# A change to a kernel

A Trainium2 kernel in raw Bass. Each change is traced through the code before it is run; then its result is given, and at the end why.

## The inputs

From the reference program:

~~~python
kernel_name = 'mk_vit_tower_postln_d1_tok_img1024_r4_1ee1a2'
~~~

The reference program's inputs, by name, type and shape:

~~~text
x: float32 [64, 3, 96, 96]
L0_tok_W: float32 [256, 768]
L0_tok_b: float32 [256]
L0_tok_cls_token: float32 [1, 1, 256]
L0_tok_pos_enc: float32 [1, 37, 256]
L0_attn_W_in: float32 [1024, 256]
L0_attn_conv_w: float32 [512, 1, 4]
L0_attn_conv_b: float32 [512]
L0_attn_W_x: float32 [33, 512]
L0_attn_W_dt: float32 [512, 1]
L0_attn_b_dt: float32 [512]
L0_attn_A_log: float32 [512, 16]
L0_attn_D_param: float32 [512]
L0_attn_W_out: float32 [256, 512]
L0_ffn_gate_w: float32 [32, 256]
L0_ffn_expert_gate: float32 [32, 128, 256]
L0_ffn_expert_up: float32 [32, 128, 256]
L0_ffn_expert_down: float32 [32, 256, 128]
L0_ffn_shared_gate_w: float32 [128, 256]
L0_ffn_shared_up_w: float32 [128, 256]
L0_ffn_shared_down_w: float32 [256, 128]
~~~

## The kernel

This version passes the check below. Parts that the changes do not touch are left out, as marked.

~~~python
from contextlib import ExitStack
import concourse.bass as bass
from concourse import mybir
F32 = mybir.dt.float32
BF16 = mybir.dt.bfloat16
I32 = mybir.dt.int32
U32 = mybir.dt.uint32
ALU = mybir.AluOpType
ACT = mybir.ActivationFunctionType
AX = mybir.AxisListType
P = 128
IMAGES, CHANNELS, SIDE, PATCH = 64, 3, 96, 16
GRID = SIDE // PATCH
PATCHES = GRID * GRID
TOKENS = PATCHES + 1
ROWS_ALL = IMAGES * TOKENS
FEATS = CHANNELS * PATCH * PATCH
DM, DI, STATES, TAPS = 256, 512, 16, 4
EXPERTS, TOPK, GROUPS, TOPG, HID = 32, 8, 8, 4, 128
PER_GROUP = EXPERTS // GROUPS
TI = 6
TILES = -(-IMAGES // TI)
N = TI * TOKENS
HALF = N // 2
NP = TI * PATCHES
KF, KM, KI = FEATS // P, DM // P, DI // P
FIRST_IMAGES = IMAGES - (TILES - 1) * TI
ROWS = 2 * STATES
SPLIT = 3 * ROWS
SPLITS = 4
BLOCKS = (ROWS_ALL * TOPK + EXPERTS * (P - 1)) // P
ROW = DM + EXPERTS
EW = 3 * DM
# ... lines 34 to 44 stand in the diff
AHEAD = XG - 3
AT_BASE, AT_ADD, AT_STATS, AT_SHIFT, AT_OUT, AT_SEND = -1, 5, 17, 23, 24, 28
LAST_ROWS = tuple((b, TOPK - 1 - j) for j in range(3) for b in range(2)) + tuple((b, k) for b in range(2) for k in (4, 3, 2, 1, 0))
LAST_HALF = 11
LOGITS = 2 * N
# ... lines 50 to 53 left out
def width(t):
    return TOKENS * images(t)
def half(t):
    return width(t) // 2
def row0(t):
    return 0 if t == 0 else FIRST_IMAGES * TOKENS + N * (t - 1)
def scatter_rows(t):
    return -(-half(t) // 16) * 16
def blocks_by(t):
    return ((row0(t) + width(t)) * TOPK + EXPERTS * (P - 1)) // P
def pieces_of(t):
    cut = half(t) // 16 * 16
    return (0, cut), (cut, half(t))
def token_rows(rows, t):
    return rows[row0(t):row0(t) + width(t), :].rearrange("(b p) d -> p b d", b=2)
# ... lines 69 to 75 stand in the diff
        def ps(name):
            return ctx.enter_context(nc.psum_tensor(name, [P, 512], F32))
        def sem(name):
            return ctx.enter_context(nc.semaphore(name))
        arena = sb("arena", [P, ARENA])
        taken = [0]
        def carve(n):
            taken[0] += n
            return arena[:, taken[0] - n:taken[0]]
        tokw = carve(KF * DM).rearrange("p (k d) -> p k d", k=KF)
        patches = carve(KF * NP)
        inw_x = carve(KM * DI).rearrange("p (k d) -> p k d", k=KM)
        diag_w = carve(KI * TAPS * P).rearrange("p (c a d) -> p c a d", c=KI, a=TAPS)
        x_d = carve(2 * N)
        xw = carve(KI * SPLIT).rearrange("p (c a r) -> p c a r", c=KI, a=3)
        dtw = carve(KI * P).rearrange("p (c d) -> p c d", c=KI)
        logs, soft, small, series = (carve(KI * N) for _ in range(4))
        x2 = [carve(KI * N) for _ in range(2)]
        delta_odd, du_odd = carve(KI * N), carve(KI * N)
        assert taken[0] <= ARENA - 10 * KI * N and ARENA - 10 * KI * N >= EARLY_EXPERTS * EW
        taken[0] = ARENA - 10 * KI * N
        at_drive = taken[0]
# ... lines 98 to 104 stand in the diff
        inw_z = sb("inw_z", [P, KM, DI])
        outw = sb("outw", [P, KI, DM])
        gatew = sb("gatew", [P, KM, EXPERTS])
        sharedw = sb("sharedw", [P, EW])
# ... lines 109 to 120 left out
        before = sb("before", [P, P])
# ... lines 122 to 124 left out
        sel = sb("sel", [SPLIT, ROWS, P], BF16)
        bias_rows = sb("bias_rows", [SPLIT, DI], BF16)
        bias_mid = sb("bias_mid", [SPLIT, DI], BF16)
        one_rows = sb("one_rows", [SPLIT, N], BF16)
# ... lines 129 to 132 left out
        mixer_own = sb("mixer_own", [P, 5, KI * N])
        z_raw, z2, gated, delta_even, du_even = (mixer_own[:, n] for n in range(5))
        delta, du = [delta_even, delta_odd], [du_even, du_odd]
        bc_rows = [sb(f"bc_rows{q}", [SPLIT, N], BF16) for q in range(2)]
        rest = sb("rest", [SPLIT, N])
# ... lines 138 to 196 left out
        assert XG * ROW + YS * DM <= 5 * KI * N
        xt = [sb(f"xt{q}", [P, DM]) for q in range(2)]
        silu_g = [sb(f"silu_g{q}", [P, HID]) for q in range(2)]
# ... lines 200 to 205 stand in the diff
        D = [ps("D0"), ps("D1")]
        F = ps("F")
        K = ps("K")
        PX, PG, PH, PY = Y, BC, D, [F, K]
        def pair(bank, t):
            return bank[:, 0:2 * width(t)].rearrange("p (c n) -> p c n", c=2)
# ... lines 212 to 241 left out
        bc_split = sem("bc_split")
        dt_taken = sem("dt_taken")
        soft_exp = sem("soft_exp")
        small_done = sem("small_done")
        series_done = sem("series_done")
        product_done = sem("product_done")
        soft_ln = sem("soft_ln")
        soft_sum = sem("soft_sum")
# ... lines 250 to 256 stand in the diff
        scan_done = sem("scan_done")
        read_done = sem("read_done")
# ... lines 259 to 278 left out
        winv_done = sem("winv_done")
# ... lines 280 to 299 left out
        scattered_last = [sem(f"scattered_last{k}") for k in range(TOPK)]
        expert_done = sem("expert_done")
# ... lines 302 to 308 stand in the diff
        gu_done = sem("gu_done")
        g_silu = sem("g_silu")
# ... lines 311 to 328 left out
        CONV_LOADS = [(inw_x, w_in_x), (convw[:], conv_w),
                      (bias, conv_b.broadcast_to([SPLIT, DI]))]
        MIXER_LOADS = [(inw_z[:], w_in_z), (alog[:], a_log), (xw_raw[:], w_x), (dpar[:], d_par), (dt_scale[:], w_dt),
                       (dt_bias[:], b_dt)]
        LATER_LOADS = [(outw[:], w_out), (gatew[:], gate_w), (sharedw[:], shared)]
# ... lines 334 to 338 left out
        FILLS = 6
        def by_pool(g):
            return g % STATES not in OWN
        def pooled(g):
            return sum(by_pool(n) for n in range(g))
        def scattered_by(t):
            return 16 * 16 * (t // 2 + 1)
        def refine(pool, h, step, done, ready):
            nc.gpsimd.tensor_scalar(var_eps[0:h], mv[0:h, :, 1], EPS, None, ALU.add).then_inc(step, 1)
            nc.gpsimd.tensor_scalar(shift[0:h], mv[0:h, :, 0], -1.0, None, ALU.mult).then_inc(step, 1)
# ... lines 349 to 351 left out
            nc.gpsimd.tensor_tensor(shift[0:h], shift[0:h], rstd[0:h], ALU.mult).then_inc(ready, 1)
# ... lines 353 to 358 left out
        def _(sp):
            sp.dma_start(tokw, w_tok).then_inc(tokw_in, 16)
            sp.dma_start(cut_patches(patches, 0), x[0][:, :, 0:PATCHES * images(0)]).then_inc(patches_in, 16)
            for to, of in EMBED_LOADS:
                sp.dma_start(to, of).then_inc(embed_in, 16)
            for to, of in CONV_LOADS:
                sp.dma_start(to, of).then_inc(conv_in, 16)
            for to, of in MIXER_LOADS:
                sp.dma_start(to, of).then_inc(mixer_in, 16)
            for to, of in LATER_LOADS:
                sp.dma_start(to, of).then_inc(later_in, 16)
            def load_patches(n):
                sp.wait_ge(tok_done, KM * n)
                sp.dma_start(cut_patches(patches, n), x[n]).then_inc(patches_in, 16)
            def send_base(t):
                sp.wait_ge(base_done, t + 1)
                for lo, hi in pieces_of(t):
                    sp.dma_start(token_rows(bases, t)[lo:hi], base[lo:hi]).then_inc(base_sent, 16)
            load_patches(1)
            load_patches(2)
            sp.wait_ge(filler_step, 1)
            whole = BLOCKS // FILLS
            for f in range(FILLS):
                lo, hi = f * whole, BLOCKS if f == FILLS - 1 else (f + 1) * whole
                sp.dma_start(pool_rows[lo * P:hi * P, :].rearrange("(b p) d -> p b d", p=P),
                             filler[:, None, :].broadcast_to([P, hi - lo, ROW])).then_inc(filled, 16)
# ... lines 385 to 389 left out
            sp.wait_ge(x_added, TILES)
            sp.wait_ge(du_done, TILES)
# ... lines 392 to 398 stand in the diff
                if t == 0:
                    sp.wait_ge(base_sent, 32 * TILES)
                if t >= TOT:
                    sp.wait_ge(out_sent[t % TOT], 32 * (t // TOT))
                for lo, hi in pieces_of(t):
                    sp.dma_start(total[t % TOT][lo:hi], token_rows(bases, t)[lo:hi]).then_inc(base_in[t % TOT], 16)
            def send(t):
                sp.wait_ge(out_done, 2 * t + 2)
                for lo, hi in pieces_of(t):
                    sp.dma_start(token_rows(out, t)[lo:hi], total[t % TOT][lo:hi]).then_inc(out_sent[t % TOT], 16)
            for b in range(BLOCKS + XG):
                if b >= XG:
                    sp.wait_ge(ys_done, b - XG + 1)
                    sp.dma_start(y_rows[(b - XG) * P:(b - XG + 1) * P, :], ys[(b - XG) % YS]).then_inc(written[(b - XG) % YS], 16)
                if b < TOPK:
                    sp.wait_ge(scattered_last[TOPK - 1 - b], 32)
                if b == TOPK:
                    send_base(TILES - 1)
                if b < BLOCKS:
                    sp.dma_start(xg[b % XG], pool_rows[b * P:(b + 1) * P, :]).then_inc(block_in[b % XG], 16)
# ... lines 419 to 427 left out
            for b in range(2):
                sp.wait_ge(out_done, 2 * last + b + 1)
                for lo, hi in pieces_of(last):
                    sp.dma_start(token_rows(out, last)[lo:hi, b], total[last % TOT][lo:hi, b]).then_inc(out_sent[last % TOT], 16)
            for q in range(YS):
                sp.wait_ge(written[q], 16 * ((BLOCKS - 1 - q) // YS + 1))
            for q in range(TOT):
                sp.wait_ge(out_sent[q], 32 * ((TILES - 1 - q) // TOT + 1 + (q == last % TOT)))
        @block.gpsimd
        def _(pool):
# ... lines 438 to 474 left out
            def allocation(t):
# ... lines 476 to 496 left out
                in_turn(nc.gpsimd.tensor_scalar(full_rows[:], had[:], float(P), None, ALU.mult))
# ... lines 498 to 500 left out
                in_turn(nc.gpsimd.tensor_tensor(in_old[0:h], in_old[0:h], both(off_diff, h), ALU.mult))
                in_turn(nc.gpsimd.tensor_tensor(slot1[0:h], rank[0:h], both(new_off, h), ALU.add))
                in_turn(nc.gpsimd.tensor_tensor(slot1[0:h], slot1[0:h], in_old[0:h], ALU.add))
                nc.gpsimd.tensor_tensor(slot1[0:h], slot1[0:h], chosen[0:h], ALU.mult).then_inc(slots_done, 1)
                assert done[0] == ALLOC * (t + 1)
                yield
            def close(t):
# ... lines 508 to 514 left out
                in_turn(nc.gpsimd.tensor_tensor(opened[:], opened[:], off_diff[:], ALU.mult))
# ... lines 516 to 525 left out
            def scatter(t, b, k, landed):
                q, r = t % 2, scatter_rows(t)
                nc.gpsimd.indirect_dma_start(
# ... lines 529 to 542 stand in the diff
                pool.wait_ge(soft_sum, n + 1)
                nc.gpsimd.tensor_tensor(cut(small, n), cut(small, n), cut(series, n), ALU.mult).then_inc(product_done, 1)
            def refine_mixed(t):
# ... lines 546 to 549 left out
            def pieces(i, s):
                t, n = i - 1, i + 1
                back, mix, front = i >= 1, 0 <= i < TILES, n < TILES
                first, second = ALLOCATE if front else ALLOCATE_LAST
                if back and mix and s == first:
                    allocating[0] = allocation(t)
                if back and mix and s in (first, second):
                    next(allocating[0])
                if i >= 2 and mix:
                    of = SCATTERS if front else SCATTERS_LAST
                    for at in range(sum(of[:s]), sum(of[:s + 1])):
                        if at == 0:
                            rows_ready(i - 2)
                        scatter(i - 2, at // TOPK, at % TOPK, scattered[i % 2])
                if back and front and s == 15:
                    close(t)
            allocating = [None]
            for i in range(-1, TILES):
                for s in range(STATES):
                    g = STATES * i + s
                    if i >= 1 and s == 5:
# ... lines 571 to 579 stand in the diff
                    pool.wait_ge(last_eps, 1)
                    nc.gpsimd.tensor_tensor(rstd[0:HALF], var_eps[0:HALF], minus_half[0:HALF], ALU.pow).then_inc(last_root, 1)
                scatter(TILES - 2, at // TOPK, at % TOPK, scattered[(TILES - 2) % 2])
# ... lines 583 to 586 left out
            def gather(t, k, b, landed):
                r = scatter_rows(t)
                nc.gpsimd.indirect_dma_start(
                    out=gat[0:r, k, b, :], out_offset=None, in_=y_rows[0:(blocks_by(t) - k) * P, :],
# ... lines 591 to 621 left out
        def _(pe):
            pe.wait_ge(tokw_in, 16)
            def project_patches(n, m):
# ... lines 625 to 629 left out
                for k in range(KF):
                    mm = nc.tensor.matmul(F[:, m * np_:(m + 1) * np_], tokw[:, k, m * P:(m + 1) * P],
                                          cut_patches(patches, n)[:, k, :], start=(k == 0), stop=(k == KF - 1))
                mm.then_inc(tok_done, 1)
            def project_x(n, b):
# ... lines 635 to 641 left out
                for c in range(2):
                    for k in range(KM):
                        at = 2 * b + c
                        mm = nc.tensor.matmul(F[:, c * w:(c + 1) * w].rearrange("p (a t) -> p a t", t=TOKENS), inw_x[:, k, at * P:(at + 1) * P],
                                              h0[n % 3][:, k, 0:images(n), :], start=(k == 0), stop=(k == KM - 1))
                mm.then_inc(x_d_done, 1)
# ... lines 648 to 663 left out
            def project_dt(n):
# ... lines 665 to 667 left out
                w = width(n)
                for c in range(KI):
                    mm = nc.tensor.matmul(F[:, 0:w], dtw[:, c, :], cut(x2[n % 2], n)[:, c, :], start=(c == 0), stop=(c == KI - 1))
                mm.then_inc(dt_done, 1)
            def project_bc(n):
                if n > 1:
                    pe.wait_ge(base_done, n - 1)
                w = width(n)
                for c in range(KI):
                    mm = nc.tensor.matmul(K[0:SPLIT, N:N + w], xw[:, c].rearrange("p a b -> p (a b)"), cut(x2[n % 2], n)[:, c, :],
                                          start=(c == 0), stop=(c == KI - 1))
                mm.then_inc(rows_done, 1)
            def project_z(n, b):
                if b == 1:
                    pe.wait_ge(z_taken, 2 * n + 1)
                else:
# ... lines 684 to 687 left out
                    pe.wait_ge(bc_split, SPLITS * n + 2)
                w = width(n)
                for c in range(2):
                    for k in range(KM):
                        at = 2 * b + c
                        mm = nc.tensor.matmul(K[:, c * w:(c + 1) * w].rearrange("p (a t) -> p a t", t=TOKENS),
                                              inw_z[:, k, at * P:(at + 1) * P], h0[n % 3][:, k, 0:images(n), :],
# ... lines 695 to 714 stand in the diff
                for c in range(KI):
                    mm = nc.tensor.matmul(Y[c // 2][:, (c % 2) * w:(c % 2 + 1) * w], diag_d[:, c, :], cut(x2[i % 2], i)[:, c, :],
                                          start=False, stop=False, skip_group_check=True)
                mm.then_inc(x_added, 1)
            def add_up(g):
                i, s = divmod(g, STATES)
                if s == 0 and i > 0:
                    pe.wait_ge(gated_done, 2 * i)
                pe.wait_ge(read_done, g + 1)
                w = 2 * width(i)
                for j in range(2):
                    mm = nc.tensor.matmul(Y[j][:, 0:w], ident[:], read[g % 3][:, j * w:(j + 1) * w], start=(s == 0),
                                          stop=(s == STATES - 1), skip_group_check=True)
                mm.then_inc(y_added, 1)
            def add_tokens(t):
# ... lines 730 to 734 left out
                for b in range(2):
                    for m in range(KM):
                        nc.tensor.matmul(K[0:h, b * DM + m * P:b * DM + (m + 1) * P],
                                         h0[t % 3][:, m, b * a:(b + 1) * a, :].rearrange("p a t -> p (a t)"), ident[:],
                                         start=True, stop=False, skip_group_check=True)
            def project_out(t, b):
                h = half(t)
                to = K[0:h, b * DM:(b + 1) * DM]
# ... lines 743 to 746 left out
                for c in range(KI):
                    mm = nc.tensor.matmul(to, cut(gated, t)[:, c, b * h:(b + 1) * h], outw[:, c, :], start=False, stop=(c == KI - 1),
                                          skip_group_check=True)
                mm.then_inc(mixed, 1)
            def turn_h1(t):
                h, w = half(t), width(t)
                pe.wait_ge(h1_done, t + 1)
                for b in range(2):
                    for m in range(KM):
                        mm = nc.tensor.transpose(K[:, m * w + b * h:m * w + (b + 1) * h], hrow[t % 2][0:h, b, m * P:(m + 1) * P],
                                                 ident[0:h, 0:h])
                mm.then_inc(h1t_done, 1)
            def route(t):
                h = half(t)
                pe.wait_ge(h1t_copied, t + 1)
                for b in range(2):
                    for k in range(KM):
                        mm = nc.tensor.matmul(K[0:h, LOGITS + b * EXPERTS:LOGITS + (b + 1) * EXPERTS], cut(h1t, t, KM)[:, k, b * h:(b + 1) * h],
                                              gatew[:, k, :], start=(k == 0), stop=(k == KM - 1))
                mm.then_inc(logits_done, 1)
            def shared_gate_up(t):
# ... lines 768 to 770 left out
                for g in range(2):
                    for k in range(KM):
                        mm = nc.tensor.matmul(K[:, g * w:(g + 1) * w], sharedw[:, k * DM + g * P:k * DM + (g + 1) * P],
                                              cut(h1t, t, KM)[:, k, :], start=(k == 0), stop=(k == KM - 1))
                mm.then_inc(shared_gu, 1)
            def shared_down(t):
                h = half(t)
                pe.wait_ge(shared_hid, t + 1)
                for b in range(2):
                    mm = nc.tensor.matmul(K[0:h, b * DM:(b + 1) * DM], hid_s[:, b * h:(b + 1) * h], sharedw[:, 2 * DM:3 * DM],
                                          start=True, stop=True)
                mm.then_inc(shared_out, 1)
# ... lines 783 to 797 left out
            def pieces(i, s):
                t, n = i - 1, i + 1
                back, mix, front = i >= 1, 0 <= i < TILES, n < TILES
                if front and s == 0:
                    convolve(n, 1)
                if i == TILES - 1 and s == 2:
                    add_x(i)
                if back and s == 0:
                    add_tokens(t)
                if back and s in (2, 3):
                    project_out(t, s - 2)
                if front and s == 4:
                    project_x(n, 1)
                if front and s == 6:
                    convolve(n, 2)
                if back and s == 6:
                    turn_h1(t)
                if back and s == 7:
                    route(t)
                    if mix:
                        shared_gate_up(t)
                if front and s == 8:
                    convolve(n, 3)
                if back and not mix and s == 8:
                    shared_gate_up(t)
                if back and mix and s == 9:
                    shared_down(t)
                if front and s == 10:
                    project_dt(n)
                if back and s == (10 if mix else 11):
                    rank_chosen(t)
                if front and s == 10:
                    project_bc(n)
                if front and s in (12, 14):
                    project_z(n, (s - 12) // 2)
                if i + 2 < TILES:
                    if s in (11, 13):
                        project_patches(i + 2, (s - 11) // 2)
                    if s == 14:
                        project_x(i + 2, 0)
                    if s == 15:
                        convolve(i + 2, 0)
                if 0 <= i < TILES - 1 and s == 13:
                    add_x(i)
# ... lines 842 to 844 left out
            project_x(0, 0)
            convolve(0, 0)
# ... lines 847 to 869 stand in the diff
                                      skip_runtime_bounds_check_because="an expert's number, 0 to 31, times its weights' size")
            def turn_x(b):
                pe.wait_ge(block_in[b % XG], 16 * (b // XG + 1))
                for k in range(KM):
                    mm = nc.tensor.transpose(PX[b % 2][:, k * P:(k + 1) * P], xg[b % XG][:, k * P:(k + 1) * P], ident[:])
                mm.then_inc(xt_done, 1)
            def gate_up(b, weights):
                pe.wait_ge(xt_copied, b + 1)
                for k in range(KM):
                    mm = nc.tensor.matmul(PG[b % 2][:, 0:DM], xt[b % 2][:, k * P:(k + 1) * P], weights[k], start=(k == 0),
                                          stop=(k == KM - 1))
                mm.then_inc(gu_done, 1)
# ... lines 882 to 892 left out
            for b in range(BLOCKS + 3):
                if b < BLOCKS:
                    turn_x(b)
                if 0 <= b - 1 < BLOCKS:
                    gate_up(b - 1, [arena[:, bass.ds(at[b - 1] + k * DM, DM)] for k in range(KM)])
# ... lines 898 to 904 left out
        def _(act):
            nc.scalar.preload_act_table_set("natural_log_exp_and_others")
            act.wait_ge(pick_step, 2)
            nc.scalar.activation(sel[:], pick[:, :, None].broadcast_to([SPLIT, ROWS, P]), ACT.Copy).then_inc(sel_done, 1)
# ... lines 909 to 912 left out
            def copy_x_d(n, b):
# ... lines 914 to 916 left out
                nc.scalar.activation(x_d[:, 0:2 * width(n)], F[:, 0:2 * width(n)], ACT.Copy).then_inc(x_d_copied, 1)
            def take_conv(n):
                act.wait_ge(conv_done, KI * n + 2)
                if n > 1:
                    act.wait_ge(x_added, n - 1)
                    act.wait_ge(du_done, n - 1)
                nc.scalar.activation(cut(x2[n % 2], n)[:, 0:2, :], pair(F, n), ACT.Copy).then_inc(conv_taken, 1)
# ... lines 924 to 928 left out
            def take_z(n, b):
# ... lines 930 to 932 left out
                nc.scalar.activation(cut(z_raw, n)[:, 2 * b:2 * b + 2, :], pair(K, n), ACT.Copy).then_inc(z_taken, 1)
# ... lines 934 to 938 left out
            def take_dt(n, c):
                if c == 0:
                    act.wait_ge(dt_done, n + 1)
                    if n > 0:
                        act.wait_ge(du_done, n)
                nc.scalar.activation(cut(soft, n)[:, c, :], F[:, 0:width(n)], ACT.Abs, scale=dt_scale[:, c:c + 1], bias=dt_bias[:, c:c + 1])
                last = nc.scalar.activation(cut(delta[n % 2], n)[:, c, :], F[:, 0:width(n)], ACT.Relu, scale=dt_scale[:, c:c + 1],
# ... lines 946 to 948 left out
            def split(n, part):
                w, at, rows = width(n), SPLITS * n, bc_rows[n % 2]
# ... lines 951 to 962 stand in the diff
            def softplus_series(n):
                act.wait_ge(small_done, n + 1)
                nc.scalar.activation(cut(series, n), cut(small, n), ACT.Identity, scale=-0.5, bias=one_col[:]).then_inc(series_done, 1)
            def softplus_ln(n):
                act.wait_ge(soft_exp, n + 1)
# ... lines 968 to 979 stand in the diff
                    act.wait_ge(scan_done, 2 * (g - 1) + b + 1)
                elif b == 0:
# ... lines 982 to 984 left out
                w = width(i)
# ... lines 986 to 991 left out
            def normalise(t):
# ... lines 993 to 996 left out
                elif t == 0:
                    act.wait_ge(cleared, CLEARED)
                for b in range(2):
                    last = nc.scalar.activation(hrow[q][0:h, b, 0:DM], K[0:h, b * DM:(b + 1) * DM], ACT.Identity,
                                                scale=rstd[0:h, b:b + 1], bias=shift[0:h, b:b + 1])
                last.then_inc(h1_done, 1)
            def copy_h1t(t):
# ... lines 1004 to 1006 left out
                nc.scalar.activation(cut(h1t, t, KM), pair(K, t), ACT.Copy).then_inc(h1t_copied, 1)
# ... lines 1008 to 1018 left out
            def shared_gate(t):
# ... lines 1020 to 1022 left out
                nc.scalar.activation(silu_s[:, 0:width(t)], K[:, 0:width(t)], ACT.Silu).then_inc(shared_silu, 1)
            def take_ranks(t):
# ... lines 1025 to 1031 left out
                nc.scalar.activation(count[:], K[:, 2 * EXPERTS:3 * EXPERTS], ACT.Copy).then_inc(rank_taken, 1)
            def slot_numbers(t):
# ... lines 1034 to 1037 left out
                elif t == 0:
                    act.wait_ge(ints_step, 9)
                nc.scalar.activation(slot_of[t % 2][0:h], slot8[0:h], ACT.Copy).then_inc(slot_ready, 1)
                nc.scalar.activation(slot_all[0:h, t], slot8[0:h], ACT.Copy).then_inc(all_slots, 1)
            def weights(t):
                h = half(t)
                act.wait_ge(winv_done, t + 1)
                for b in range(2):
                    last = nc.scalar.activation(hrow[t % 2][0:h, b, DM:ROW], wsel[0:h, b, :], ACT.Copy, scale=winv[0:h, b:b + 1])
                last.then_inc(weights_done, 1)
            def pieces(i, s):
                t, n = i - 1, i + 1
                back, mix, front = i >= 1, 0 <= i < TILES, n < TILES
                if i >= 2 and mix and s == 1:
                    slot_numbers(i - 2)
                if front and s == 1:
                    take_conv(n)
                if front and s == 5:
                    copy_x_d(n, 1)
                if back and s == 5:
                    normalise(t)
                if back and s == 6:
                    copy_h1t(t)
                if back and s == 7:
                    logit_exp(t)
                if back and s == (8 if mix else 9):
                    shared_gate(t)
                if front and s == 8:
                    silu_conv(n)
                if mix and s == 8:
                    silu_z(i)
                if mix and s == 8:
# ... lines 1070 to 1085 stand in the diff
                    copy_x_d(i + 2, 0)
# ... lines 1087 to 1094 stand in the diff
            copy_x_d(0, 0)
# ... lines 1096 to 1109 stand in the diff
                return nc.values_load(at_column[0:1, b:b + 1], engines=[mybir.EngineType.Activation], min_val=0, max_val=EXPERTS - 1,
                                      skip_runtime_bounds_check_because="an expert's number, 0 to 31")
            def copy_x(b):
                act.wait_ge(xt_done, b + 1)
                nc.scalar.activation(xt[b % 2][:], PX[b % 2][:, 0:DM], ACT.Copy).then_inc(xt_copied, 1)
# ... lines 1115 to 1117 left out
            def weigh(b, column):
# ... lines 1119 to 1121 left out
                nc.scalar.activation(ys[b % YS], PY[b % 2][:, 0:DM], ACT.Copy,
# ... lines 1123 to 1143 left out
        def _(dve):
# ... lines 1145 to 1186 left out
            def set_up_mixer():
# ... lines 1188 to 1192 left out
                for c in range(KI):
                    nc.vector.tensor_scalar(diag_d[:, c, :], ident[:], dpar[:, c:c + 1], None, ALU.mult)
                dve.wait_ge(aexp_done, 2)
                nc.vector.tensor_scalar(aneg[:].rearrange("p s c -> p c s"), aexp[:].rearrange("p (c s) -> p c s", c=KI),
                                        -1.0, None, ALU.mult).then_inc(mixer_setup, 1)
            def split(n, part):
                w, at = width(n), SPLITS * n
                rows, bank = bc_rows[n % 2], K[:, N:2 * N]
                if part == 0:
                    dve.wait_ge(bc_split, at + 1)
                    nc.vector.tensor_tensor(rest[:, 0:w], bank[0:SPLIT, 0:w], rows[:, 0:w], ALU.subtract).then_inc(bc_split, 1)
                    return
                dve.wait_ge(bc_split, at + 3)
                nc.vector.tensor_tensor(rows[2 * ROWS:SPLIT, 0:w], rest[2 * ROWS:SPLIT, 0:w], mid[2 * ROWS:SPLIT, 0:w],
                                        ALU.subtract).then_inc(bc_split, 1)
            def softplus_small(n):
                dve.wait_ge(soft_exp, n + 1)
                nc.vector.tensor_scalar(cut(small, n), cut(soft, n), SMALL, None, ALU.min).then_inc(small_done, 1)
            def softplus_large(n):
                dve.wait_ge(small_done, n + 1)
                dve.wait_ge(soft_ln, n + 1)
                nc.vector.scalar_tensor_tensor(cut(soft, n), cut(logs, n), ln_small[:], cut(delta[n % 2], n), ALU.max,
                                               ALU.add).then_inc(soft_sum, 1)
            def softplus_sum(n):
                dve.wait_ge(soft_sum, n + 1)
# ... lines 1218 to 1220 left out
            def delta_x(n):
                dve.wait_ge(delta_done, n + 1)
                dve.wait_ge(x2_done, 2 * n + 2)
# ... lines 1224 to 1234 stand in the diff
                lo, hi = 2 * b * width(i), 2 * (b + 1) * width(i)
                dve.wait_ge(decay_done, 2 * g + b + 1)
                if b == 0:
                    if by_pool(g):
                        dve.wait_ge(drive_done, pooled(g + 1))
                    else:
                        dve.wait_ge(own_drive, g + 1 - pooled(g + 1))
                nc.vector.tensor_tensor_scan(state[g % 2][:, lo:hi], D[b][:, 0:hi - lo], drive[g % DRIVES][:, lo:hi], 0.0, ALU.mult,
                                             ALU.add).then_inc(scan_done, 1)
# ... lines 1244 to 1257 stand in the diff
                dve.wait_ge(y_added, STATES * (t + 1))
                if t > 0:
                    dve.wait_ge(mixed, 2 * t)
                for b in range(2):
                    nc.vector.tensor_tensor(cut(gated, t)[:, 2 * b:2 * b + 2, :], pair(Y[b], t), cut(z2, t)[:, 2 * b:2 * b + 2, :],
                                            ALU.mult).then_inc(gated_done, 1)
            def moments(t):
# ... lines 1265 to 1268 left out
                for b in range(2):
                    nc.vector.bn_stats(stats[0:h, b, :], K[0:h, b * DM:(b + 1) * DM]).then_inc(stats_done, 1)
# ... lines 1271 to 1277 left out
            def last_shift(t):
                h = half(t)
                dve.wait_ge(last_root, 1)
                nc.vector.scalar_tensor_tensor(shift[0:h], mv[0:h, :, 0], -1.0, rstd[0:h], ALU.mult, ALU.mult).then_inc(rstd_done, 1)
            def shared_expert(t):
                w = width(t)
# ... lines 1284 to 1286 left out
                nc.vector.tensor_tensor(hid_s[:, 0:w], silu_s[:, 0:w], K[:, w:2 * w], ALU.mult).then_inc(shared_hid, 1)
# ... lines 1288 to 1294 left out
            def router(t):
# ... lines 1296 to 1318 left out
                yield
                in_turn(nc.vector.tensor_tensor(
                    masked[0:h].rearrange("p b (g e) -> p b g e", g=GROUPS), score[0:h].rearrange("p b (g e) -> p b g e", g=GROUPS),
                    gmask[0:h, :, :, None].broadcast_to([h, 2, GROUPS, PER_GROUP]), ALU.mult))
# ... lines 1323 to 1326 left out
                for b in range(2):
                    hold()
# ... lines 1329 to 1335 stand in the diff
                in_turn(nc.vector.tensor_reduce(wsum[0:h], wsel[0:h], AX.X, ALU.add))
                in_turn(nc.vector.tensor_scalar(wsum[0:h], wsum[0:h], 1e-12, None, ALU.max))
                nc.vector.reciprocal(winv[0:h], wsum[0:h]).then_inc(winv_done, 1)
                assert done[0] == ROUTE * (t + 1), done
                yield
# ... lines 1341 to 1345 left out
            def prepare_last(t):
                has, are, end = nblocks[(t + 1) % 2], seen[(t + 1) % 2], ends[(t + 1) % 2]
                nc.vector.tensor_scalar(seen_part[:], are[:], 63.25, 1.0 / P, ALU.add, ALU.mult)
                in_last_turn(nc.vector.scalar_tensor_tensor(opened[:], fresh[:], 0.0, off_diff[:], ALU.is_gt, ALU.mult))
                nc.vector.scalar_tensor_tensor(full_rows[:], has[:], float(P), are[:], ALU.mult, ALU.subtract)
# ... lines 1351 to 1354 left out
            def allocate_last(t):
# ... lines 1356 to 1359 left out
                in_last_turn(nc.vector.scalar_tensor_tensor(new_int[:], bank[:, 2 * EXPERTS:3 * EXPERTS], 1.0 / P, seen_part[:],
                                                            ALU.mult, ALU.add))
                in_last_turn(nc.vector.tensor_tensor(fresh[:], new_int[:], had[:], ALU.subtract))
                nc.vector.tensor_tensor(in_old[0:h], ranks, both(full_rows, h), ALU.is_lt)
                in_last_turn(nc.vector.tensor_tensor_scan(end[:], ones[:, 0:EXPERTS], fresh[:], last[:, EXPERTS - 1:EXPERTS], ALU.mult, ALU.add))
                in_last_turn(nc.vector.tensor_tensor(new_off[:], end[:], new_int[:], ALU.subtract))
                in_last_turn(nc.vector.scalar_tensor_tensor(new_off[:], new_off[:], float(P), were[:], ALU.mult, ALU.add))
# ... lines 1367 to 1370 left out
                nc.vector.tensor_tensor(slot1[0:h], slot1[0:h], chosen[0:h], ALU.mult).then_inc(slots_done, 1)
            def add_blocks(t, g):
                dve.wait_ge(alloc_step, ALLOC * t + 5)
                dve.wait_ge(decay_done, 2 * g + 1)
                nc.vector.tensor_tensor_scan(ends[(t + 1) % 2][:], D[0][:, 0:1].broadcast_to([P, EXPERTS]), fresh[:],
# ... lines 1376 to 1393 left out
            def pieces(i, s):
                t, n = i - 1, i + 1
                back, mix, front = i >= 1, 0 <= i < TILES, n < TILES
                if back and s == 0:
                    gate(t)
                if i >= 2 and mix and s == 0:
                    slots(i - 2)
                if i == TILES - 1 and s == 15:
# ... lines 1402 to 1408 stand in the diff
                if i == TILES and s == 1:
                    prepare_last(t - 1)
                if i == TILES and s == 5:
                    last_shift(t)
                if back and mix and s == 9:
                    residual(t)
                if front and s == 11:
                    split(n, 0)
                if i + 2 < TILES and s == 13 and mix:
                    tokens(i + 2)
                if front and s == 14:
                    softplus_sum(n)
                    delta_x(n)
                    if not mix:
                        tokens(n + 1)
                if i == TILES and s == 11:
                    allocate_last(t)
                    slots(t)
                    close_last(t)
# ... lines 1428 to 1457 left out
            nc.vector.tensor_scalar(at_weight[:], F[0:1, 0:2 * P], float(EW), None, ALU.mult).then_inc(table_ready, 1)
            nc.vector.tensor_copy(at_column[:], F[0:1, 0:2 * P]).then_inc(table_ready, 1)
            residual(TILES - 1)
            def hidden(b):
                dve.wait_ge(g_silu, b + 1)
                nc.vector.tensor_tensor(hid[b % 2][:], silu_g[b % 2][:], PG[b % 2][:, HID:2 * HID], ALU.mult).then_inc(hid_done, 1)
# ... lines 1464 to 1466 left out
            def add_rows(t, k):
# ... lines 1468 to 1473 left out
                nc.vector.tensor_tensor(total[t % TOT][0:h], total[t % TOT][0:h], gat[0:h, k], ALU.add).then_inc(summed, 1)
            def add_last_rows(at):
# ... lines 1476 to 1486 left out
                nc.vector.tensor_tensor(total[t % TOT][0:h, b], total[t % TOT][0:h, b], gat[0:h, k, b], ALU.add).then_inc(summed, 1)
# ... lines 1488 to 1529 left out
def kernel(**inputs):
# ... lines 1531 to 1543 left out
    def expert(gate, up, down):
# ... lines 1545 to 1547 left out
        return _np.concatenate([gu, down.transpose(2, 0, 1)], axis=2).reshape(P, e * EW)
    w_in = rows(a["L0_attn_W_in"].T)
    given = {
# ... lines 1551 to 1565 left out
        "gate_w": rows(a["L0_ffn_gate_w"].T),
        "experts": expert(a["L0_ffn_expert_gate"], a["L0_ffn_expert_up"], a["L0_ffn_expert_down"]),
        "shared": expert(*(a[f"L0_ffn_shared_{n}_w"][None] for n in ("gate", "up", "down"))),
    }
    nc = _bacc.Bacc("TRN2", target_bir_lowering=False, num_devices=1)
    arrays, args = {}, []
    for name, v in given.items():
        v = _np.ascontiguousarray(v)
        arrays[f"in_{name}_dram"] = v
        args.append(nc.dram_tensor(f"in_{name}_dram", v.shape, _mybir.dt.from_np(v.dtype), kind="ExternalInput").ap())
    args.append(nc.dram_tensor("out_dram", (ROWS_ALL, DM), _mybir.dt.float32, kind="ExternalOutput").ap())
# ... lines 1577 to 1582 stand in the diff
~~~

## The check

Each version is built for the chip and then run in the instruction-level simulator with its race detector on. The run must end, and the outputs must be finite and agree with the reference within bounds. A version can fail by a data race, a semaphore race, a deadlock, NaN or inf, wrong values, a read of memory that it has not written, or a refusal by the build. The simulator fills memory that was never written with NaN and refuses most reads of bytes that still belong to an earlier tile. The race detector takes semaphore waits and drains, with what follows from them, as order. Queue order serves between TensorE's matmuls and transposes, except in the row-tile case below; on another engine it does not order a compute instruction's write after an earlier compute instruction's read, whatever the distance. It also counts as data races, when nothing orders them, two engines on one PSUM bank and 32-partition quadrant, reads included; two matmuls from different row tiles of one tiling mode into one bank and quadrant; and two Pool instructions in which different Q7 cores both read or both write the same 16 partitions, the cores being counted from each operand's start partition. A wait on an engine's compute instruction covers its earlier compute instructions. Most reads of SBUF or PSUM bytes last written under another tensor's name are refused, padding included.

## Change 1, to the kernel above

~~~diff
--- before.py
+++ after.py
@@ -34,11 +34,12 @@
 ARENA = EXPERTS * EW
 EARLY_EXPERTS = 20
 XG, YS, TOT = 8, 6, 3
-DRIVES, B_ROWS = 4, 4
+DRIVES = 4
 OWN = (0,)
 ALLOCATE, ALLOCATE_LAST = (12, 14), (11, 13)
 EARLY_SCATTERS = 6
-B_FIRST = (1, 8, 9, 10, 11, 12, 13, 14)
+B_PARTS = (0, 4, 8, 16)
+HELD = (9, 12, 13)
 SCATTERS = (0, 0, 1, 1, 1, 0, 1, 1, 2, 3, 2, 2, 1, 1, 0, 0)
 SCATTERS_LAST = (0, 0, 2, 2, 1, 1, 1, 2, 2, 1, 2, 1, 1, 0, 0, 0)
 MAGIC = float(2 ** 23)
@@ -69,7 +70,7 @@
 def cut(buf, t, c=KI):
     return buf[:, 0:c * width(t)].rearrange("p (c n) -> p c n", c=c)
 def build(nc, x, w_tok, b_tok, cls_tok, pos, w_in_x, w_in_z, conv_w, conv_b, w_x, w_dt, b_dt, a_log, d_par, w_out,
-          gate_w, experts, shared, out, pool_rows, y_rows, bases):
+          gate_w, experts, shared, out, pool_rows, y_rows, bases, b_all):
     with ExitStack() as ctx:
         def sb(name, shape, dt=F32):
             return ctx.enter_context(nc.sbuf_tensor(name, shape, dt))
@@ -98,7 +99,6 @@
         drive = [carve(KI * N) for _ in range(DRIVES)]
         state = [carve(KI * N) for _ in range(2)]
         read = [carve(KI * N) for _ in range(3)]
-        b_row = [carve(N) for _ in range(B_ROWS)]
         assert taken[0] <= ARENA
         at_bias = at_drive + 2 * KI * N
         bias, bias_rest = (arena[0:SPLIT, at_bias + q * DI:at_bias + (q + 1) * DI] for q in range(2))
@@ -200,6 +200,8 @@
         hid = [sb(f"hid{q}", [P, HID]) for q in range(2)]
         hidt = [sb(f"hidt{q}", [P, HID]) for q in range(2)]
         gat = sb("gat", [P, TOPK, 2, DM])
+        b_row = gat[:].rearrange("p k b d -> p (k b d)")[:, 0:STATES * N].rearrange("p (s n) -> p s n", s=STATES)
+        b_flat = sb("b_flat", [STATES, N])
         total = [sb(f"total{q}", [P, 2, DM]) for q in range(TOT)]
         Y = [ps("Y0"), ps("Y1")]
         BC = [ps("BC0"), ps("BC1")]
@@ -250,7 +252,9 @@
         delta_done = sem("delta_done")
         du_done = sem("du_done")
         bc_done = sem("bc_done")
-        b_copied = sem("b_copied")
+        b_taken = sem("b_taken")
+        b_sent = sem("b_sent")
+        b_in = [sem(f"b_in{q}") for q in range(2)]
         decay_done = sem("decay_done")
         drive_done = sem("drive_done")
         own_drive = sem("own_drive")
@@ -302,7 +306,6 @@
         table_done = sem("table_done")
         table_ready = sem("table_ready")
         experts_in = sem("experts_in")
-        rest_experts_in = sem("rest_experts_in")
         block_in = [sem(f"block_in{q}") for q in range(XG)]
         xt_done = sem("xt_done")
         xt_copied = sem("xt_copied")
@@ -392,7 +395,7 @@
             sp.wait_ge(scan_done, 2 * STATES * (TILES - 1))
             sp.dma_start(arena[:, 0:EARLY_EXPERTS * EW], experts[:, 0:EARLY_EXPERTS * EW]).then_inc(experts_in, 16)
             sp.wait_ge(y_added, STATES * TILES)
-            sp.dma_start(arena[:, EARLY_EXPERTS * EW:], experts[:, EARLY_EXPERTS * EW:]).then_inc(rest_experts_in, 16)
+            sp.dma_start(arena[:, EARLY_EXPERTS * EW:], experts[:, EARLY_EXPERTS * EW:]).then_inc(experts_in, 16)
             sp.wait_ge(scattered[TILES % 2], scattered_by(TILES - 2))
             sp.wait_ge(scattered[(TILES - 1) % 2], scattered_by(TILES - 3))
             def load_base(t):
@@ -529,14 +532,24 @@
                     out=pool_rows, out_offset=bass.IndirectOffsetOnAxis(ap=slot_of[q][0:r, b, k:k + 1], axis=0),
                     in_=hrow[q][0:r, b, :], in_offset=None).then_inc(landed, 16)
             def drives(g):
-                i = g // STATES
-                pool.wait_ge(b_copied, pooled(g + 1))
-                if g % STATES == 1:
+                i, s = divmod(g, STATES)
+                if s == 1:
                     pool.wait_ge(du_done, i + 1)
+                for q in range(2):
+                    if s == max(B_PARTS[q], 1):
+                        pool.wait_ge(b_in[q], 16 * (i + 1))
+                if s == 2:
+                    pool.wait_ge(own_drive, i + 1)
+                if s == 11 and i >= 1:
+                    pool.wait_ge(winv_done, i)
+                if s == 14 and i + 1 < TILES:
+                    pool.wait_ge(small_done, i + 2)
+                if s == 15 and i + 1 < TILES:
+                    pool.wait_ge(soft_sum, i + 2)
                 if g >= DRIVES:
                     pool.wait_ge(scan_done, 2 * (g - DRIVES + 1))
                 nc.gpsimd.tensor_tensor(cut(drive[g % DRIVES], i), cut(du[i % 2], i),
-                                        b_row[pooled(g) % B_ROWS][:, None, 0:width(i)].broadcast_to([P, KI, width(i)]), ALU.mult
+                                        b_row[:, s:s + 1, 0:width(i)].broadcast_to([P, KI, width(i)]), ALU.mult
                                         ).then_inc(drive_done, 1)
             def multiply_series(n):
                 pool.wait_ge(series_done, n + 1)
@@ -571,9 +584,12 @@
                         refine_mixed(i - 1)
                     if i + 1 < TILES and s == 14:
                         multiply_series(i + 1)
+                    if s in HELD:
+                        pieces(i, s)
                     if 0 <= g + 2 < STATES * TILES and by_pool(g + 2):
                         drives(g + 2)
-                    pieces(i, s)
+                    if s not in HELD:
+                        pieces(i, s)
             rows_ready(TILES - 2)
             for at in range(2 * TOPK):
                 if at == EARLY_SCATTERS:
@@ -695,20 +711,17 @@
                                               start=(k == 0), stop=(k == KM - 1))
                 mm.then_inc(z_done, 1)
             def spread(g):
-                if (g + 1) % STATES == 0 and g + 1 < STATES * TILES:
-                    pe.wait_ge(bc_split, SPLITS * ((g + 1) // STATES + 1))
-                    if g < 0:
+                i, s = divmod(g, STATES)
+                if s == 0:
+                    pe.wait_ge(bc_split, SPLITS * (i + 1))
+                    if g == 0:
                         pe.wait_ge(sel_done, 1)
-                if g == 1:
-                    pe.wait_ge(own_drive, 1)
-                if g >= 2:
-                    pe.wait_ge(read_done, g - 1)
-                for j, state_ in ((0, g + 1), (1, g)):
-                    if 0 <= state_ < STATES * TILES:
-                        i, s = divmod(state_, STATES)
-                        w = width(i)
-                        mm = nc.tensor.matmul(BC[g % 2][:, j * N:j * N + w], sel[:, STATES * j + s, :], bc_rows[i % 2][:, 0:w],
-                                              start=True, stop=True)
+                if g >= 4:
+                    pe.wait_ge(read_done, g - 2)
+                w = width(i)
+                for j in range(2):
+                    mm = nc.tensor.matmul(BC[g // 2 % 2][:, j * N:j * N + w], sel[:, STATES + s + j, :], bc_rows[i % 2][:, 0:w],
+                                          start=True, stop=True)
                 mm.then_inc(bc_done, 1)
             def add_x(i):
                 w = width(i)
@@ -847,23 +860,20 @@
             for i in range(-1, TILES + 1):
                 for s in range(STATES):
                     g = STATES * i + s
-                    if g == -2:
-                        spread(0)
                     pieces(i, s)
-                    if -1 <= g + 2 < STATES * TILES and g != -2:
-                        spread(g + 2)
                     if 0 <= i < TILES:
                         if s == 1:
                             add_up(g - 1)
                         if s > 0:
                             add_up(g)
+                    if g % 2 == 1 and 0 <= g + 3 < STATES * TILES:
+                        spread(g + 3)
             pe.wait_ge(expert_done, 2)
             for j in range(2):
                 mm = nc.tensor.matmul(F[0:1, j * P:(j + 1) * P], block_expert[:, j:j + 1], ident[:], start=True, stop=True)
             mm.then_inc(table_done, 1)
             shared_down(TILES - 1)
-            pe.wait_ge(experts_in, 16)
-            pe.wait_ge(rest_experts_in, 16)
+            pe.wait_ge(experts_in, 32)
             pe.wait_ge(table_ready, 2)
             def weight_at(b):
                 return nc.values_load(at_weight[0:1, b:b + 1], engines=[mybir.EngineType.PE], min_val=0, max_val=(EXPERTS - 1) * EW,
@@ -951,12 +961,27 @@
                 if part == 0:
                     act.wait_ge(rows_done, n + 1)
                     if n > 1:
-                        act.wait_ge(bc_done, STATES * (n - 1) + 1)
+                        act.wait_ge(bc_done, STATES // 2 * (n - 1))
+                    if n > 0:
+                        act.wait_ge(b_sent, 16 * n)
+                    nc.scalar.activation(b_flat[:, 0:w], K[0:STATES, N:N + w], ACT.Copy).then_inc(b_taken, 1)
                     nc.scalar.activation(rows[:, 0:w], K[0:SPLIT, N:N + w], ACT.Copy).then_inc(bc_split, 1)
                     return
                 act.wait_ge(bc_split, at + 2)
                 nc.scalar.activation(mid[:, 0:w], rest[:, 0:w], ACT.Copy)
                 nc.scalar.activation(rows[ROWS:2 * ROWS, 0:w], rest[ROWS:2 * ROWS, 0:w], ACT.Copy).then_inc(bc_split, 1)
+            def send_b(n):
+                act.wait_ge(b_taken, n + 1)
+                if n > 0:
+                    act.wait_ge(b_in[1], 16 * n)
+                nc.scalar.dma_start(b_all[:, 0:width(n)], b_flat[:, 0:width(n)]).then_inc(b_sent, 16)
+            def load_b(n, q):
+                w, lo, hi = width(n), B_PARTS[q], B_PARTS[q + 1]
+                act.wait_ge(b_sent, 16 * (n + 1))
+                if n > 0:
+                    act.wait_ge(drive_done, pooled(STATES * (n - 1) + hi))
+                    act.wait_ge(own_drive, n)
+                nc.scalar.dma_start(b_row[:, lo:hi, 0:w], b_all[None, lo:hi, 0:w].broadcast_to([P, hi - lo, w])).then_inc(b_in[q], 16)
             def softplus_exp(n):
                 act.wait_ge(dt_taken, n + 1)
                 nc.scalar.activation(cut(soft, n), cut(soft, n), ACT.Exp, scale=-1.0).then_inc(soft_exp, 1)
@@ -968,12 +993,6 @@
                 if n > 0:
                     act.wait_ge(soft_sum, n)
                 nc.scalar.activation(cut(logs, n), cut(soft, n), ACT.Ln, bias=one_col[:]).then_inc(soft_ln, 1)
-            def copy_b(g):
-                w = width(g // STATES)
-                act.wait_ge(bc_done, g + 1)
-                if pooled(g) >= B_ROWS:
-                    act.wait_ge(drive_done, pooled(g) - B_ROWS + 1)
-                nc.scalar.activation(b_row[pooled(g) % B_ROWS][:, 0:w], BC[(g - 1) % 2][:, 0:w], ACT.Copy).then_inc(b_copied, 1)
             def decays(g, b):
                 i, s = divmod(g, STATES)
                 if g >= 1:
@@ -1070,16 +1089,19 @@
                     nc.scalar.preload_act_table_set("natural_log_exp_and_others")
                 if front and s == 10:
                     for c in range(KI):
-                        if c == KI - 1 and mix:
-                            copy_b(STATES * i + s + 3)
                         take_dt(n, c)
                 if back and mix and s == 10:
                     take_ranks(t)
                 if front and s == 10:
                     split(n, 0)
+                if front and s == 10:
+                    send_b(n)
                 if front and s == 11:
                     split(n, 1)
                     softplus_exp(n)
+                    load_b(n, 0)
+                if front and s == 15:
+                    load_b(n, 1)
                 if front and s == 14:
                     take_z(n, 1)
                 if i + 2 < TILES and s == 14:
@@ -1087,8 +1109,6 @@
                 if back and s == (13 if front else 11):
                     weights(t)
                 if front and s == 12:
-                    if mix:
-                        copy_b(STATES * i + s + 3)
                     softplus_ln(n)
                     softplus_series(n)
                     take_z(n, 0)
@@ -1096,14 +1116,9 @@
             for i in range(-1, TILES + 1):
                 for s in range(STATES):
                     g = STATES * i + s
-                    pooled_next = 0 <= g + 2 < STATES * TILES and by_pool(g + 2)
-                    if pooled_next and s in B_FIRST and not (s in (11, 13) and i + 1 < TILES):
-                        copy_b(g + 2)
                     for b in range(2):
                         if 0 <= g + 1 < STATES * TILES:
                             decays(g + 1, b)
-                        if b == 0 and pooled_next and s not in B_FIRST:
-                            copy_b(g + 2)
                     pieces(i, s)
             act.wait_ge(table_ready, 2)
             def column_at(b):
@@ -1224,11 +1239,10 @@
                 nc.vector.tensor_tensor(cut(du[n % 2], n), cut(x2[n % 2], n), cut(delta[n % 2], n), ALU.mult).then_inc(du_done, 1)
             def drives(g):
                 i = g // STATES
-                dve.wait_ge(bc_done, g + 1)
-                if g % STATES == 0:
-                    dve.wait_ge(du_done, i + 1)
+                dve.wait_ge(b_in[0], 16 * (i + 1))
+                dve.wait_ge(du_done, i + 1)
                 nc.vector.tensor_tensor(cut(drive[g % DRIVES], i), cut(du[i % 2], i),
-                                        BC[(g - 1) % 2][:, None, 0:width(i)].broadcast_to([P, KI, width(i)]), ALU.mult
+                                        b_row[:, 0:1, 0:width(i)].broadcast_to([P, KI, width(i)]), ALU.mult
                                         ).then_inc(own_drive, 1)
             def scan(g, b):
                 i, s = divmod(g, STATES)
@@ -1244,14 +1258,11 @@
             def reads(g):
                 i, s = divmod(g, STATES)
                 dve.wait_ge(scan_done, 2 * g + 2)
-                if g + 1 == STATES * TILES:
-                    dve.wait_ge(bc_done, g + 2)
-                elif by_pool(g + 1):
-                    dve.wait_ge(b_copied, pooled(g + 2))
-                if g >= 3 and s < 4:
+                dve.wait_ge(bc_done, g // 2 + 1)
+                if g >= 3:
                     dve.wait_ge(y_added, g - 2)
                 nc.vector.tensor_tensor(cut(read[g % 3], i), cut(state[g % 2], i),
-                                        BC[g % 2][:, None, N:N + width(i)].broadcast_to([P, KI, width(i)]),
+                                        BC[g // 2 % 2][:, None, g % 2 * N:g % 2 * N + width(i)].broadcast_to([P, KI, width(i)]),
                                         ALU.mult).then_inc(read_done, 1)
             def gate(t):
                 dve.wait_ge(z2_done, t + 1)
@@ -1329,7 +1340,6 @@
                     last = nc.vector.match_replace(eleft[0:h, b, :], etop[0:h, b, :], masked[0:h, b, :], -1.0)
                 in_turn(last)
                 nc.vector.tensor_scalar(chosen[0:h], eleft[0:h], -1.0, None, ALU.is_equal).then_inc(chosen_done, 1)
-                yield
                 if t > 0:
                     dve.wait_ge(weights_done, t)
                 in_turn(nc.vector.scalar_tensor_tensor(wsel[0:h], eleft[0:h], -1.0, masked[0:h], ALU.is_equal, ALU.mult))
@@ -1402,7 +1412,7 @@
                     slots(i - 1)
                 if back and s == 4:
                     moments(t)
-                if back and s in (8, 9, 10):
+                if back and s in (8, 9):
                     if s == 8:
                         routing[0] = router(t)
                     next(routing[0])
@@ -1577,6 +1587,7 @@
     args.append(nc.dram_tensor("pool_dram", ((BLOCKS + 32) * P, ROW), _mybir.dt.float32, kind="Internal").ap())
     args.append(nc.dram_tensor("y_dram", (BLOCKS * P, DM), _mybir.dt.float32, kind="Internal").ap())
     args.append(nc.dram_tensor("base_dram", (ROWS_ALL, DM), _mybir.dt.float32, kind="Internal").ap())
+    args.append(nc.dram_tensor("b_dram", (STATES, N), _mybir.dt.float32, kind="Internal").ap())
     build(nc, *args)
     r = _run(nc, [arrays], core_ids=[0])
     return _np.ascontiguousarray(r.results[0]["out_dram"].reshape(IMAGES, TOKENS, DM))
~~~

### Trace

1. The diff, hunk by hunk.
 - Constants: `B_ROWS` and `B_FIRST` go; `B_PARTS = (0, 4, 8, 16)` and `HELD` arrive.
 - `build` gains `b_all`, a DRAM tensor of `(STATES, N)`.
 - The arena loses the four `b_row` buffers. `b_row` becomes a view of `gat`, shaped [P, 16, N]. `b_flat` is a new [16, N] SBUF tensor.
 - Semaphores: `b_copied` and `rest_experts_in` go; `b_taken`, `b_sent`, `b_in[0..1]` arrive.
 - SP: the second expert load increments `experts_in`.
 - Pool: `drives` has new waits and reads `b_row[:, s]`; `pieces` goes before `drives` for s in `HELD`.
 - PE: `spread` now handles two C rows per bank, on BC[g // 2 % 2]; its calls move; the expert wait becomes 32.
 - ACT: `split` fills `b_flat`; `send_b` and `load_b` are added; `copy_b` is removed.
 - DVE: `drives` reads `b_row[:, 0:1]`; `reads` uses the new bank index; `router` loses one yield.
 - `kernel` creates `b_dram`.

2. Does the view fit? N = 6 * 37 = 222, so STATES * N = 3552 floats. `gat` holds 8 * 2 * 256 = 4096 floats per partition. It fits, and the name in memory stays `gat`. The arena carve falls from 10 to 9 buffers of 888 floats in the tail, below `ARENA`. `b_flat` adds 888 bytes per partition. The total of SBUF cannot be formed from the printed lines.

3. Expert semaphore: two DMAs give 16 each and PE waits `experts_in, 32`. The Trainium skill's DMA page warns that a partial count shared by two transfers in flight proves nothing. Here 32 is the whole count of both, so the wait closes the question.

4. PE `spread`. It is called for g odd with g+3 >= 0: g = -3 gives spread(0), g = -1 gives spread(2), g = 1 gives spread(4), and so on up to spread(16 * TILES - 2). Spread(0) writes BC[0] with `sel` columns 16 and 17; spread(2) writes BC[1]; spread(4) rewrites BC[0] after `read_done >= 2`, which covers reads 0 and 1. The index STATES + s + j peaks at 16 + 14 + 1 = 31, inside ROWS = 32. Reads(g) waits `bc_done, g // 2 + 1`: g = 0 and 1 wait for 1, g = 2 for 2. Columns 0 and N hold the even and odd state. This closes.
 Could it deadlock? Spread(16) is issued at g = 13 and needs `read_done >= 14`, that is read 13, which needs `bc_done >= 7`, given by spread(12) at g = 9. It also needs `bc_split >= 8`, given by work of ACT and DVE around s = 11. No cycle appears.

5. `bc_rows` reuse: `split(n, 0)` for n = 2 waits `bc_done, 8`. Spreads 0, 2, ..., 14 of image group 0 are eight increments, all of PE's readers of `bc_rows[0]`. Closed.

6. `b_flat`: ACT writes it from K[0:16] after `rows_done`, and for n > 0 after `b_sent >= 16 * n`, so the previous send has finished reading. `send_b(n)` waits `b_taken, n + 1`. PSUM is read by ACT and the result goes to SBUF; DMA touches SBUF and DRAM only. Legal.

7. `b_all` reuse: could `send_b(n)` overwrite rows still being read? It waits `b_in[1], 16 * n`, which covers the second load. For the first load, DVE's `drives` waits `b_in[0]` before `own_drive`, its scans follow, and ACT's `decays` wait for those scans before s = 10. Closed.

8. Which states does `load_b` fill? The lines are `lo, hi = B_PARTS[q], B_PARTS[q + 1]` and the DMA to `b_row[:, lo:hi, 0:w]`. The calls are `load_b(n, 0)` at s = 11 and `load_b(n, 1)` at s = 15.
 q = 0: lo = 0, hi = 4.
 q = 1: lo = 4, hi = 8.
 The third interval (8, 16) would need q = 2. No added line calls it, and `b_in` has only two entries. So `b_row[:, 8:16]` has no load for any n.

9. Are those rows read? In Pool's `drives(g)`, `i, s = divmod(g, STATES)` and the operand is `b_row[:, s:s + 1, 0:width(i)]`. `OWN = (0,)`, so Pool handles s = 1 to 15. For i = 0:
 - s = 1 waits `b_in[0] >= 16` and reads row 1, loaded.
 - s = 4 waits `b_in[1] >= 16` (max(B_PARTS[1], 1) = 4) and reads row 4, loaded.
 - s = 7 reads row 7, loaded.
 - s = 8 meets no b_in wait, since the loop is `for q in range(2)`. It reads `b_row[:, 8]`, floats 1776 onward of `gat`.

10. Could anything else have written floats 1776 to 3551 of `gat`? The printed writer is the gather, which fills `gat[0:r, k, b, :]` from `y_rows` in the expert phase, long after group 0. A clear of `gat` among the left-out lines is not visible. The printed `cleared` wait stands before writes of `hrow`, and nothing printed ties it to `gat`. On the printed lines the bytes are never written before drives(8).

11. Does the machine reach drives(8)? Drives 1 to 7 need `du_done`, `own_drive >= 1` and scans. For g = 8 the wait is `scan_done >= 2 * 5 = 10`, that is scans 0 to 4, fed by drives 0 to 4, all from loaded rows. ACT's `load_b(0, 1)` needs only `b_sent >= 16`, as n = 0 skips the other waits. So drives(8) is reached on every schedule. Its product then enters `tensor_tensor_scan` of state 8 and the sum in Y.

12. Remaining places. The `winv_done` wait at s = 11 is issued in loop step 9, and DVE's router ends at s = 9 now that a yield and the s = 10 call are both gone; the two resumptions match two of the generator's stops as far as the printed part shows. The waits on `small_done` and `soft_sum` at s = 14 and 15 depend partly on call sites left out. For group 0 they come after state 8 in Pool's order. The gather into `gat` comes after expert output, which follows all drives.

13. Weighing: the refill counts, banks and reuse waits close. The one certain fault is that half of the B rows, states 8 to 15, are never loaded, and the first reader is Pool's `drives(8)`. The forecast is a read of never-written memory. Its NaN would show downstream as the symptom if the read itself were not reported, and wrong finite values would need a clear of `gat` that is not printed.

Verdict before the run: it reads memory that it has not written, or goes out of bounds (chance of passing: 3 in 100).

### Result

The version read memory that it had not written, or went out of bounds.

~~~text
RuntimeError: Attempt to read data for sbuf tensor gat (id: 111) accessed memory that's uninitialized
~~~

## Trying a fix

Steps 8 and 9 found this. The uninitialized `gat` is the tensor under `b_row`; its id 111 is only a label. Both `load_b` calls stop at row 8, so rows 8 to 15 lack data. Two intervals covering all 16 rows suit the two calls and semaphores.

~~~diff
--- before.py
+++ after.py
@@ -39,5 +39,5 @@
 ALLOCATE, ALLOCATE_LAST = (12, 14), (11, 13)
 EARLY_SCATTERS = 6
-B_PARTS = (0, 4, 8, 16)
+B_PARTS = (0, 4, 16)
 HELD = (9, 12, 13)
 SCATTERS = (0, 0, 1, 1, 1, 0, 1, 1, 2, 3, 2, 2, 1, 1, 0, 0)
~~~

Part 1 now loads rows 4 to 15, and drives(4) waits for it before Pool reads any of them. Before a refill, `hi = 16` makes ACT wait for all 15 pooled drives of the previous group. Drive 15 is issued at Pool step 13 and its decay precedes ACT step 15, so no printed cycle appears. Left-out call sites for the `small_done` and `soft_sum` waits remain a deadlock risk, and later groups have not been run yet. Chance of passing: 77 in 100.

The patched version passed the check.

The patched version passes, so the two loads fill all 16 rows and the fault is cured; it was not run on a chip. The `small_done` and `soft_sum` waits, named as a deadlock risk that rests on left-out call sites, did not block this run. The failing version's first load ended before row 4 and only its second ended before row 8, so "stop at row 8" fits the two calls taken together. The `drive_done` wait before the refill of rows 4 to 7 now names state 15's drive, not state 7's. No run tested the other hunks alone.

## Why change 1 failed

The rule that bytes must be written before they are read comes from the check and the message. Before the change, `copy_b` wrote one `b_row` buffer for each pooled state, and `b_copied` held each drive until its own copy was there.

A chip would be harmed too (not run). By the code, states 8 to 15 of every image group would be driven by whatever `gat` holds instead of B, with no load ever correcting it.

The trace in hindsight. The forecast was right, and by the real cause. Steps 8, 9 and 11 decide it, and they hold. Step 10 left open a clear of `gat` in left-out lines; the message rules out one that covers the bytes read. Step 2's SBUF total and step 12's call sites and generator stops rest on left-out lines. The failing version was built and ran as far as a read of `gat`, so its tensors fit in SBUF. The failing run does not settle step 12's waits, nor the order checks in steps 4 to 7. The patched version passes with those lines unchanged, which supports them in the simulator.

To carry over. When a change loads a buffer in parts cut by a tuple of bounds, count the intervals against the load calls and the semaphores, and check that the last loaded bound reaches the highest index any reader uses.
